# Choice of PSUM bank for the early query-stacking matmuls in a hand-synchronised AdaLN attention and MoE kernel

A Trainium2 kernel in raw Bass, reviewed for correctness before it was run.

## The reference

~~~python
import numpy as np
import jax
import jax.numpy as jnp
def _softmax(x, axis=-1):
    return jax.nn.softmax(x, axis=axis)
def _gelu(x):
    return jax.nn.gelu(x, approximate=True)
def _silu(x):
    return jax.nn.silu(x)
def _sigmoid(x):
    return jax.nn.sigmoid(x)
def _layernorm(x, axis=-1, eps=1e-05):
    m = jnp.mean(x, axis=axis, keepdims=True)
    v = jnp.var(x, axis=axis, keepdims=True)
    return (x - m) / jnp.sqrt(v + eps)
def _scatter_add(tgt, idx, src, axis=0):
    return tgt.at[idx].add(src)
def _segment_sum(src, seg, n):
    return jax.ops.segment_sum(src, seg, n)
kernel_name = 'mk_adaln_d1_jaxref_r4_22f9aa'
def setup_inputs(seed: int=0):
    np.random.seed(seed)
    _w = jnp.asarray
    def _L0_attn_setup():
        import jax, jax.numpy as jnp
        import numpy as np
        EPS = 1e-06
        ROPE_BASE = 10000.0
        def rmsnorm(x, w):
            return x * jax.lax.rsqrt(jnp.mean(x * x, axis=-1, keepdims=True) + EPS) * w
        def apply_rope(x, seq_axis_len):
            hd = x.shape[-1]
            inv_freq = 1.0 / ROPE_BASE ** (jnp.arange(0, hd, 2, dtype=jnp.float32) / hd)
            ang = jnp.arange(seq_axis_len, dtype=jnp.float32)[:, None] * inv_freq[None, :]
            cos = jnp.concatenate([jnp.cos(ang), jnp.cos(ang)], axis=-1)
            sin = jnp.concatenate([jnp.sin(ang), jnp.sin(ang)], axis=-1)
            x1, x2 = (x[..., :hd // 2], x[..., hd // 2:])
            rot = jnp.concatenate([-x2, x1], axis=-1)
            return x * cos + rot * sin
        key = jax.random.key(seed)
        ks = jax.random.split(key, 9)
        B, S, D, H = (2, 512, 512, 16)
        hd = D // H
        s = 0.02
        return {'x': jax.random.normal(ks[0], (B, S, D), dtype=jnp.float32), 'Wq': jax.random.normal(ks[1], (D, D), dtype=jnp.float32) * s, 'Wk': jax.random.normal(ks[2], (hd, D), dtype=jnp.float32) * s, 'Wv': jax.random.normal(ks[3], (hd, D), dtype=jnp.float32) * s, 'Wo': jax.random.normal(ks[4], (D, D), dtype=jnp.float32) * s, 'w_pre': jnp.ones((D,), dtype=jnp.float32), 'w_qn': jnp.ones((hd,), dtype=jnp.float32), 'w_kn': jnp.ones((hd,), dtype=jnp.float32)}
    _L0_attn_in = _L0_attn_setup()
    def _L0_ffn_setup():
        import jax, jax.numpy as jnp
        import numpy as np
        from jax import lax
        E = 64
        H = 512
        I = 176
        G = 8
        TOPK_GROUP = 4
        K = 8
        B, S = (2, 512)
        N = B * S
        CAP = 2 * N * K // E
        SCALE = 2.5
        def _route(x, router_weight, e_bias):
            logits = x.astype(jnp.float32) @ router_weight.astype(jnp.float32).T
            scores = jax.nn.sigmoid(logits)
            sc = scores + e_bias
            n = x.shape[0]
            group_scores = lax.top_k(sc.reshape(n, G, E // G), 2)[0].sum(-1)
            grp_idx = lax.top_k(group_scores, TOPK_GROUP)[1]
            group_mask = jnp.zeros((n, G), jnp.float32).at[jnp.arange(n)[:, None], grp_idx].set(1.0)
            score_mask = jnp.repeat(group_mask, E // G, axis=1)
            masked = jnp.where(score_mask > 0, sc, 0.0)
            topk_idx = lax.top_k(masked, K)[1]
            topk_w = jnp.take_along_axis(scores, topk_idx, axis=1)
            topk_w = topk_w / (topk_w.sum(-1, keepdims=True) + 1e-20)
            return (topk_idx, topk_w * SCALE)
        def _moe_experts(x, topk_idx, topk_w, w_gate, w_up, w_down):
            n = x.shape[0]
            flat_e = topk_idx.reshape(-1)
            rows = jnp.repeat(jnp.arange(n), K)
            oh = jax.nn.one_hot(flat_e, E, dtype=jnp.int32)
            pos = jnp.cumsum(oh, axis=0) - oh
            pos = jnp.take_along_axis(pos, flat_e[:, None], axis=1)[:, 0]
            valid = (pos < CAP).astype(x.dtype)
            p = jnp.minimum(pos, CAP - 1)
            buf = jnp.zeros((E, CAP, H), x.dtype).at[flat_e, p].add(x[rows] * valid[:, None])
            g = jnp.einsum('ech,ehi->eci', buf, w_gate)
            u = jnp.einsum('ech,ehi->eci', buf, w_up)
            y = jnp.einsum('eci,eih->ech', jax.nn.silu(g) * u, w_down)
            y_tok = y[flat_e, p] * (topk_w.reshape(-1) * valid)[:, None]
            return jnp.zeros((n, H), x.dtype).at[rows].add(y_tok)
        def _shared_mlp(x, sh_gate, sh_up, sh_down):
            return jax.nn.silu(x @ sh_gate) * (x @ sh_up) @ sh_down
        key = jax.random.key(seed)
        ks = jax.random.split(key, 9)
        f32 = jnp.float32
        return {'hidden_states': jax.random.normal(ks[0], (B, S, H), f32), 'router_weight': jax.random.normal(ks[1], (E, H), f32) * (2.0 / H) ** 0.5, 'e_bias': jnp.zeros((E,), f32), 'w_gate': jax.random.normal(ks[2], (E, H, I), f32) * (1.0 / H) ** 0.5, 'w_up': jax.random.normal(ks[3], (E, H, I), f32) * (1.0 / H) ** 0.5, 'w_down': jax.random.normal(ks[4], (E, I, H), f32) * (1.0 / I) ** 0.5, 'sh_gate': jax.random.normal(ks[5], (H, I), f32) * (1.0 / H) ** 0.5, 'sh_up': jax.random.normal(ks[6], (H, I), f32) * (1.0 / H) ** 0.5, 'sh_down': jax.random.normal(ks[7], (I, H), f32) * (1.0 / I) ** 0.5}
    _L0_ffn_in = _L0_ffn_setup()
    _L0_c = _w((lambda *s: np.random.randn(*s).astype(np.float32) * 0.05)(2, 512))
    _L0_wmod = _w((lambda *s: np.random.randn(*s).astype(np.float32) * 0.05)(512, 6 * 512) * 512 ** (-0.5))
    _d = {'L0_attn_x': _L0_attn_in['x'], 'L0_attn_Wq': _L0_attn_in['Wq'], 'L0_attn_Wk': _L0_attn_in['Wk'], 'L0_attn_Wv': _L0_attn_in['Wv'], 'L0_attn_Wo': _L0_attn_in['Wo'], 'L0_attn_w_pre': _L0_attn_in['w_pre'], 'L0_attn_w_qn': _L0_attn_in['w_qn'], 'L0_attn_w_kn': _L0_attn_in['w_kn'], 'L0_ffn_router_weight': _L0_ffn_in['router_weight'], 'L0_ffn_e_bias': _L0_ffn_in['e_bias'], 'L0_ffn_w_gate': _L0_ffn_in['w_gate'], 'L0_ffn_w_up': _L0_ffn_in['w_up'], 'L0_ffn_w_down': _L0_ffn_in['w_down'], 'L0_ffn_sh_gate': _L0_ffn_in['sh_gate'], 'L0_ffn_sh_up': _L0_ffn_in['sh_up'], 'L0_ffn_sh_down': _L0_ffn_in['sh_down'], 'L0_c': _L0_c, 'L0_wmod': _L0_wmod}
    _x0 = _d['L0_attn_x']
    _d['L0_attn_x'] = jax.random.normal(jax.random.fold_in(jax.random.key(seed), 1), (2, 1024, 512), dtype=_x0.dtype)
    del _x0
    return _d
def reference(L0_attn_x, L0_attn_Wq, L0_attn_Wk, L0_attn_Wv, L0_attn_Wo, L0_attn_w_pre, L0_attn_w_qn, L0_attn_w_kn, L0_ffn_router_weight, L0_ffn_e_bias, L0_ffn_w_gate, L0_ffn_w_up, L0_ffn_w_down, L0_ffn_sh_gate, L0_ffn_sh_up, L0_ffn_sh_down, L0_c, L0_wmod):
    def _L0_attn_ref(x, Wq, Wk, Wv, Wo, w_pre, w_qn, w_kn):
        import jax, jax.numpy as jnp
        import numpy as np
        EPS = 1e-06
        ROPE_BASE = 10000.0
        def rmsnorm(x, w):
            return x * jax.lax.rsqrt(jnp.mean(x * x, axis=-1, keepdims=True) + EPS) * w
        def apply_rope(x, seq_axis_len):
            hd = x.shape[-1]
            inv_freq = 1.0 / ROPE_BASE ** (jnp.arange(0, hd, 2, dtype=jnp.float32) / hd)
            ang = jnp.arange(seq_axis_len, dtype=jnp.float32)[:, None] * inv_freq[None, :]
            cos = jnp.concatenate([jnp.cos(ang), jnp.cos(ang)], axis=-1)
            sin = jnp.concatenate([jnp.sin(ang), jnp.sin(ang)], axis=-1)
            x1, x2 = (x[..., :hd // 2], x[..., hd // 2:])
            rot = jnp.concatenate([-x2, x1], axis=-1)
            return x * cos + rot * sin
        B, S, D = x.shape
        H = 16
        hd = D // H
        scale = hd ** (-0.5)
        q = (x @ Wq.T).reshape(B, S, H, hd).transpose(0, 2, 1, 3)
        k = x @ Wk.T
        v = x @ Wv.T
        q = apply_rope(q, S)
        k = apply_rope(k, S)
        q = rmsnorm(q, w_qn)
        k = rmsnorm(k, w_kn)
        scores = jnp.einsum('bhqd,bkd->bhqk', q, k) * scale
        causal = jnp.tril(jnp.ones((S, S), dtype=bool))
        scores = jnp.where(causal, scores, jnp.finfo(scores.dtype).min)
        attn = jax.nn.softmax(scores, axis=-1)
        out = jnp.einsum('bhqk,bkd->bhqd', attn, v)
        out = out.transpose(0, 2, 1, 3).reshape(B, S, D)
        out = rmsnorm(out, w_pre)
        return out @ Wo.T
    def _L0_ffn_ref(hidden_states, router_weight, e_bias, w_gate, w_up, w_down, sh_gate, sh_up, sh_down):
        import jax, jax.numpy as jnp
        import numpy as np
        from jax import lax
        E = 64
        H = 512
        I = 176
        G = 8
        TOPK_GROUP = 4
        K = 8
        B, S = (2, 512)
        N = B * S
        CAP = 2 * N * K // E
        SCALE = 2.5
        def _route(x, router_weight, e_bias):
            logits = x.astype(jnp.float32) @ router_weight.astype(jnp.float32).T
            scores = jax.nn.sigmoid(logits)
            sc = scores + e_bias
            n = x.shape[0]
            group_scores = lax.top_k(sc.reshape(n, G, E // G), 2)[0].sum(-1)
            grp_idx = lax.top_k(group_scores, TOPK_GROUP)[1]
            group_mask = jnp.zeros((n, G), jnp.float32).at[jnp.arange(n)[:, None], grp_idx].set(1.0)
            score_mask = jnp.repeat(group_mask, E // G, axis=1)
            masked = jnp.where(score_mask > 0, sc, 0.0)
            topk_idx = lax.top_k(masked, K)[1]
            topk_w = jnp.take_along_axis(scores, topk_idx, axis=1)
            topk_w = topk_w / (topk_w.sum(-1, keepdims=True) + 1e-20)
            return (topk_idx, topk_w * SCALE)
        def _moe_experts(x, topk_idx, topk_w, w_gate, w_up, w_down):
            n = x.shape[0]
            flat_e = topk_idx.reshape(-1)
            rows = jnp.repeat(jnp.arange(n), K)
            oh = jax.nn.one_hot(flat_e, E, dtype=jnp.int32)
            pos = jnp.cumsum(oh, axis=0) - oh
            pos = jnp.take_along_axis(pos, flat_e[:, None], axis=1)[:, 0]
            valid = (pos < CAP).astype(x.dtype)
            p = jnp.minimum(pos, CAP - 1)
            buf = jnp.zeros((E, CAP, H), x.dtype).at[flat_e, p].add(x[rows] * valid[:, None])
            g = jnp.einsum('ech,ehi->eci', buf, w_gate)
            u = jnp.einsum('ech,ehi->eci', buf, w_up)
            y = jnp.einsum('eci,eih->ech', jax.nn.silu(g) * u, w_down)
            y_tok = y[flat_e, p] * (topk_w.reshape(-1) * valid)[:, None]
            return jnp.zeros((n, H), x.dtype).at[rows].add(y_tok)
        def _shared_mlp(x, sh_gate, sh_up, sh_down):
            return jax.nn.silu(x @ sh_gate) * (x @ sh_up) @ sh_down
        orig_shape = hidden_states.shape
        x = hidden_states.reshape(-1, H)
        topk_idx, topk_w = _route(x, router_weight, e_bias)
        moe_out = _moe_experts(x, topk_idx, topk_w.astype(x.dtype), w_gate, w_up, w_down)
        out = moe_out + _shared_mlp(x, sh_gate, sh_up, sh_down)
        return out.reshape(orig_shape)
    x = L0_attn_x
    mod = (_silu(L0_c) @ L0_wmod).reshape(L0_c.shape[0], 6, 1, -1)
    sa, ca, ga, sb, cb, gb = (mod[:, 0], mod[:, 1], mod[:, 2], mod[:, 3], mod[:, 4], mod[:, 5])
    ga = (2 * (ga >= 0) - 1) * jnp.maximum(jnp.abs(ga), 0.25)
    gb = (2 * (gb >= 0) - 1) * jnp.maximum(jnp.abs(gb), 0.25)
    h = _layernorm(x, axis=-1) * (1 + ca) + sa
    x = x + ga * _L0_attn_ref(h, L0_attn_Wq, L0_attn_Wk, L0_attn_Wv, L0_attn_Wo, L0_attn_w_pre, L0_attn_w_qn, L0_attn_w_kn)
    h = _layernorm(x, axis=-1) * (1 + cb) + sb
    x = x + gb * _L0_ffn_ref(h, L0_ffn_router_weight, L0_ffn_e_bias, L0_ffn_w_gate, L0_ffn_w_up, L0_ffn_w_down, L0_ffn_sh_gate, L0_ffn_sh_up, L0_ffn_sh_down)
    return x
_drawn_inputs = setup_inputs
def setup_inputs(seed=0):
    import zlib
    import numpy as np
    out = dict(_drawn_inputs(seed))
    spreads = {'L0_attn_w_pre': (1.0, 0.2),
     'L0_attn_w_qn': (1.0, 0.2),
     'L0_attn_w_kn': (1.0, 0.555),
     'L0_ffn_e_bias': (0.0, 0.1)}
    factors = {}
    for name, (base, spread) in spreads.items():
        noise = np.random.default_rng([zlib.crc32(name.encode()), seed]).standard_normal(out[name].shape)
        drawn = base * np.exp(spread * noise) if base else spread * noise
        out[name] = jnp.asarray(drawn.astype(out[name].dtype))
    for name, factor in factors.items():
        out[name] = (out[name] * factor).astype(out[name].dtype)
    return out
~~~

## The kernel before

This version passed the check below.

Parts that the change does not touch are left out, as marked.

~~~python
import concourse.bass as bass
from concourse import mybir
from contextlib import ExitStack
B, S, D = 2, 1024, 512
H, HD = 16, 32
P = 128
NTOK = B * S
TPB = S // P
NT = NTOK // P
KC = D // P
GH = 4
NG = H // GH
E, EI, TOPK, GROUPS, TOPG = 64, 176, 8, 8, 4
CAP = 2 * 1024 * TOPK // E
HALVES = CAP // P
ROUND_P = 1.5 * 2 ** 23 * P
ROUTED_SCALE = 2.5
LN_EPS, RMS_EPS = 1e-5, 1e-6
EXTRA = CAP
IA = 112
IB = EI - IA
NSH = NTOK // CAP
TPF = 2
NF = NT // TPF
RING = 3
EARLY = 5
SERIAL = 4
ROUND = 6
ROUNDS = (E - 2) // ROUND
CW = 256
CT = CW // P
CPB = S // CW
NCHUNK = NTOK // CW
QK = 3 * HD + 2
RT = 4
LANE = 32
X_LOADS = (0, 2), (2, 4), (4, 8), (8, 12), (12, 16)
ROUTES = ((0, 4), (4, 4), (8, 4), (12, 2), (14, 2))
NR = len(ROUTES)
PROBS = 4
LAG = 2
LN_EXP_SET = 6
OFFSET = 6
FIRST, END = -3, (NT + 2) * H + H // 2
CLOSE = NCHUNK - 1
C_ID = 0
C_COS = P
C_SIN = C_COS + TPB * HD
C_EROW = C_SIN + TPB * HD
C_TRI = C_EROW + E
NCONST = C_TRI + GROUPS * GROUPS
def build_program(nc, x, c_t, wmod, wq_t, wkv_t, wo_t, w_pre, w_qn, w_kn, router_t, e_bias,
# ... lines 53 to 55 left out
    ALU, ACT, AX = mybir.AluOpType, mybir.ActivationFunctionType, mybir.AxisListType
    ds = bass.ds
    h2_dram = nc.dram_tensor("h2_dram", [NTOK + EXTRA, D + E], f32).ap()
    acc_dram = [nc.dram_tensor(f"acc_dram{p}", [NTOK + EXTRA, D], f32).ap() for p in range(2)]
    rows_dram = nc.dram_tensor("rows_dram", [B, 4 * D], f32).ap()
    ctx = ExitStack()
    with ctx:
        def sem(name):
            return ctx.enter_context(nc.semaphore(name))
        def sb(where, name, shape, dt=f32):
            return where.enter_context(nc.sbuf_tensor(name, shape, dt))
# ... lines 67 to 114 left out
        RG = RT * GROUPS
# ... lines 116 to 158 left out
        seen = sb(att, "seen", [P, E])
        seen_b = sb(att, "seen_b", [P, E], bf16)
        steps = sb(att, "steps", [P, P, 4], f16)
        row16 = sb(att, "row16", [P, RT, TOPK], f16)
        col16 = sb(att, "col16", [P, RT, TOPK], f16)
        hot_row = sb(att, "hot_row", [P, 2, P, 4], f16)
        hot_col = sb(att, "hot_col", [P, 2, E * HALVES, 4], f16)
        found = sb(att, "found", [P, E * HALVES])
        spare = sb(att, "spare", [P, E * HALVES])
        st = sb(att, "st", [P, 4, 6])
        att.close()
        moe = ExitStack()
        gb = sb(moe, "gb", [P, B, D])
        fin_a = ExitStack()
        acc_a = sb(fin_a, "acc_a", [P, NF, TPF, D])
        fin_a.close()
        sh_gu = sb(moe, "sh_gu", [P, KC, 2 * EI])
        sh_d = sb(moe, "sh_d", [IA, 2, D])
        sh_gu_hi = sb(moe, "sh_gu_hi", [P, KC, 2 * EI], f32r)
        sh_gu_lo = sb(moe, "sh_gu_lo", [P, KC, 2 * EI], f32r)
        sh_d_hi = [sb(moe, f"sh_d_hi{b}", [P, 2, D], f32r) for b in range(B)]
        sh_d_lo = [sb(moe, f"sh_d_lo{b}", [IA, D], f32r) for b in range(B)]
        sh_gated = sh_gu[:, :, :].rearrange("p c n -> p (c n)")[:, 0:2 * D].rearrange("p (a n) -> p a n", n=D)
        fin_b = ExitStack()
        acc_b = sb(fin_b, "acc_b", [P, NF, TPF, D])
        fin_b.close()
        xg = [sb(moe, f"xg{r}", [P, HALVES, D + E]) for r in range(RING)]
        x_hi = [sb(moe, f"x_hi{p}", [P, KC, CAP], f32r) for p in range(2)]
        x_lo = [sb(moe, f"x_lo{p}", [P, KC, CAP], f32r) for p in range(2)]
        gact_a = [sb(moe, f"gact_a{p}", [IA, CAP]) for p in range(2)]
        gact_b = [sb(moe, f"gact_b{p}", [IB, CAP]) for p in range(2)]
        hid = sb(moe, "hid", [IA, 2, CAP])
        hid_hi = [sb(moe, f"hid_hi{p}", [P, 2, CAP], f32r) for p in range(2)]
        hid_lo = [sb(moe, f"hid_lo{p}", [P, 2, CAP], f32r) for p in range(2)]
        y = [sb(moe, f"y{p}", [P, HALVES, D]) for p in range(2)]
        e_gu = [sb(moe, f"e_gu{p}", [P, KC, 2 * EI]) for p in range(2)]
        e_d = [sb(moe, f"e_d{p}", [IA, 2, D]) for p in range(2)]
        e_gu_hi = [sb(moe, f"e_gu_hi{p}", [P, KC, 2 * EI], f32r) for p in range(2)]
        e_gu_lo = [sb(moe, f"e_gu_lo{p}", [P, KC, 2 * EI], f32r) for p in range(2)]
        e_d_hi = [sb(moe, f"e_d_hi{p}", [P, 2, D], f32r) for p in range(2)]
        e_d_lo = [sb(moe, f"e_d_lo{p}", [IA, D], f32r) for p in range(2)]
        slots = sb(moe, "slots", [P, E * HALVES], i32)
        weight = sb(moe, "weight", [P, E * HALVES])
        moe.close()
        ps = ctx.enter_context(nc.psum_tensor("ps", [P, 8, 512], f32))
        def pair(n):
            return ps[:, 2 * n:2 * n + 2, :]
        ga, sbias, cscale = (mods[:, n, :, :] for n in range(3))
        ident = con[:, C_ID:C_ID + P]
        cos = con[:, C_COS:C_SIN].rearrange("p (t d) -> p t d", d=HD)
        sin = con[:, C_SIN:C_EROW].rearrange("p (t d) -> p t d", d=HD)
        erow = con[:, C_EROW:C_TRI]
        tri = con[:, C_TRI:NCONST].rearrange("p (a b) -> p a b", b=GROUPS)
        s_ct = sem("s_ct")
        s_mod_in = [sem(f"s_mod_in{m}") for m in range(2)]
        s_rows_in = [sem(f"s_rows_in{k}") for k in range(2)]
        s_con, s_small = sem("s_con"), sem("s_small")
        s_x = [sem(f"s_x{c}") for c in range(len(X_LOADS))]
        s_spare = sem("s_spare")
        s_steps = sem("s_steps")
        s_init = sem("s_init")
        s_wq, s_wkv, s_late = sem("s_wq"), sem("s_wkv"), sem("s_late")
        s_h2_out = [sem(f"s_h2_out{p}") for p in range(2)]
        s_wts, s_wts_out = sem("s_wts"), sem("s_wts_out")
        s_sh_w = sem("s_sh_w")
        s_wu = [sem(f"s_wu{p}") for p in range(2)]
        s_wd = [sem(f"s_wd{p}") for p in range(2)]
        s_xg = [sem(f"s_xg{r}") for r in range(RING)]
        s_eg = [sem(f"s_eg{r}") for r in range(RING)]
        s_added = [sem(f"s_added{p}") for p in range(2)]
        s_acc_a = [sem(f"s_acc_a{c}") for c in range(NF)]
        s_acc_b = [sem(f"s_acc_b{c}") for c in range(NF)]
        s_out = sem("s_out")
        s_blank, s_silu, s_first, s_firstv, s_cols, s_mod, s_modv, s_ready = (sem("s_" + n) for n in (
            "blank",             "silu", "first", "firstv", "cols", "mod", "modv", "ready"))
        s_zero = sem("s_zero")
        s_rows, s_rows_out, s_gates = sem("s_rows"), sem("s_rows_out"), sem("s_gates")
        (s_var, s_rstd, s_xn, s_xT, s_hT, s_q, s_qk, s_square, s_rope, s_ms, s_rr, s_parts, s_pack, s_packT, s_mm,
         s_max, s_nmax, s_st, s_qT) = (sem("s_" + n) for n in (
             "var", "rstd", "xn", "xT", "hT", "q", "qk", "square", "rope", "ms", "rr", "parts", "pack", "packT", "mm",
             "max", "nmax", "st", "qT"))
        s_sc, s_exp, s_mask, s_pv, s_on, s_div = (sem("s_" + n) for n in ("sc", "exp", "mask", "pv", "on", "div"))
        s_rec, s_t2, s_hi2 = (sem("s_" + n) for n in ("rec", "t2", "hi2"))
        s_kv, s_kve, s_exr, s_posr = (sem("s_" + n) for n in ("kv", "kve", "exr", "posr"))
        s_gb = sem("s_gb")
        s_pack_k, s_qp = sem("s_pack_k"), sem("s_qp")
        (s_oss, s_oms, s_orstd, s_at, s_atd, s_var2, s_rstd2, s_h2, s_h2t, s_h2T, s_lg, s_ex, s_sel,
         s_pos) = (sem("s_" + n) for n in (
             "oss", "oms", "orstd", "at", "atd", "var2", "rstd2", "h2", "h2t", "h2T", "lg", "ex", "sel",
             "pos"))
        s_hot_row, s_hot_col, s_hot, s_place, s_found, s_slots = (sem("s_" + n) for n in (
            "hot_row", "hot_col", "hot", "place", "found", "slots"))
        s_T, s_xa, s_xd, s_gu, s_act, s_hidden, s_hh, s_hid, s_dn, s_ya, s_yd = (sem("s_e" + n) for n in (
            "T", "xa", "xd", "gu", "act", "hidden", "hh", "hid", "dn", "ya", "yd"))
        s_guh, s_gul, s_dh, s_dl, s_shh, s_shl, s_shg = (sem("s_" + n) for n in (
            "guh", "gul", "dh", "dl", "shh", "shl", "shg"))
        s_fin = sem("s_fin")
        s_yfree = sem("s_yfree")
        s_step = sem("s_step")
        def hold(eng, semaphore, value):
            eng.wait_ge(semaphore, value)
            eng.sem_inc(s_step, 1)
        def accumulator(e):
            return e % 2 if e < E - SERIAL else 1
        def adds_before(e, a):
            return sum(accumulator(k) == a for k in range(e))
        def xtile(t):
            return xres[:, t, :]
        def rows(b, tile):
            return tile[:, ds(b, 1), :].rearrange("p a n -> p (a n)")
        S_BANK, PV_BANK, Z_BANK, MAX_BANK, T_BANK = 0, 2, 3, 4, 7
        MAX_BANKS = 3
        def heads_in(width):
            return min(GH, 512 // width)
        def pieces(i):
            width = (i + 1) * P
            if width <= 512:
                return H // heads_in(width)
            return H + H // heads_in(width - 512)
        def pieces_before(t):
            return sum(pieces(k % TPB) for k in range(t))
        def pieces_at(i, h):
            width = (i + 1) * P
            if width <= 512:
                k = heads_in(width)
                return [(h // k, h, k, 0, width)] if h % k == 0 else []
            k = heads_in(width - 512)
            found = [(h + h // k, h, 1, 0, 512)]
            if h % k == k - 1:
                found.append((h + h // k + 1, h + 1 - k, k, 512, width))
            return found
        def max_view(n, heads, width):
            bank = ps[:, MAX_BANK + n % MAX_BANKS, :].rearrange("p (a k) -> p a k", a=heads)
            return bank[:, :, 0:width]
        def keys(q):
            return CT * (q % CPB + 1)
        def steps_before(q):
            return sum(NG * keys(k) for k in range(q))
        def steps_at(m, lag=0):
            found = []
            for q in range(NCHUNK):
                start = (CT * q + CT) * H + OFFSET + lag
                for n in range(NG * keys(q)):
                    if start + n * CT * H // (NG * keys(q)) == m:
                        found.append((q, n // keys(q), n % keys(q)))
            return found
        def step_of(q, g, kt):
            return steps_before(q) + g * keys(q) + kt
        def masks_before(q, g, kt):
            return (q * NG + g) * CT + (kt - (keys(q) - CT))
        def first_query(q, kt):
            return max(0, kt - (keys(q) - CT)) * P
        def wide_units(n):
            return n - 2 * steps_before(CLOSE)
        def unit_bank(n):
            bank = S_BANK + n % 2 if wide_units(n) < 0 else (S_BANK, S_BANK + 1, MAX_BANK, MAX_BANK + 1)[wide_units(n) % 4]
            return ps[:, bank, :].rearrange("p (a k) -> p a k", a=2)
        WARM = {"first": 22, ("row", 0): 2, ("row", 1): 6, ("column", 0): 1, ("key_value", 0): 7, ("query", 0): 3, ("turn_x", 1): 4, ("key_value", 1): 6, ("query", 1): 3, ("turn_x", 2): 5, ("pack", 0): 6, ("pack_keys", 0): 4, ("row_max", 0): 7, ("query", 2): 3, ("turn_x", 3): 4, ("key_value", 2): 3, ("pack", 1): 2, ("pack_keys", 1): 4, ("row_max", 1): 7, ("stack", 0): 2, ("query", 3): 1, ("key_value", 3): 4, ("pack", 2): 2, ("pack_keys", 2): 4}
        MOD_AT, ROWS_AT = (2, 3, 4, 5), (6, 7, 8)
        STATS = ((0, 2), (2, 4), (4, 8), (8, 12), (12, 16))
        STATS_AT = 10, 4 * H + 4, 8 * H + 4
        def route_of(t):
            return next(r for r, (begin, n) in enumerate(ROUTES) if begin <= t < begin + n)
        COUNTED, ROUTED = 23, 33
        def route_at(r, n):
            if r < 2:
                return (RT * r + 8) * H + 6 + n // 2 + (1 if n >= COUNTED else 0)
            begin = (NT, NT + 2)[r - 2] * H + (6, -2)[r - 2]
            return begin + n // 4 if n < COUNTED else begin + 7 + (n - COUNTED) // 4
        COUNT_AT = (NT // 2 + 1) * H + 1, (NT // 2 + 5) * H + 1, route_at(2, 0) + 6, route_at(3, 0) + 6
        COUNT_BANK = Z_BANK, Z_BANK, MAX_BANK + 2, MAX_BANK + 2, Z_BANK
        HOT, HOT_LAST = (25, 36, 47, 57), (17, 20, 23, 26)
        PLACE, PLACE_LAST = (28, 39, 50, 60), (19, 22, 25, 28)
        def hot_at(t):
            return (RT * (t // RT) + 8) * H + (HOT if t < 2 * RT else HOT_LAST)[t % RT]
        def place_at(t):
            return (RT * (t // RT) + 8) * H + (PLACE if t < 2 * RT else PLACE_LAST)[t % RT]
        Z_AFTER = {RT + 1: 1, RT + 2: 3, RT + 3: 4, 2 * RT + 1: 5, 2 * RT + 2: 7, 2 * RT + 3: 8}
        def place_bank(t):
            bank = Z_BANK if t < 2 * RT else MAX_BANK + 2 if t < CT * CLOSE else MAX_BANK + 1
            return ps[:, bank, 0:E * HALVES]
        def finish(q):
            return (CT * q + 4) * H
        def gram_bank(q):
            return Z_BANK if q < CLOSE else T_BANK
        def tile_bank(t):
            return {CT * CLOSE - 1: T_BANK, CT * CLOSE + 1: MAX_BANK + 1}.get(t, Z_BANK)
        AT = {"normalise": -42, "turn_x": -38, "modulate": -37, "project_kv": -28, "project_q": -26,
              "key_value_out": -27, "query_out": -23, "squares": -22, "rotate": -15, "head_rms": -11, "split": -9,
              "second_high": -8, "pack": -4, "pack_keys": -3, "pack_out": -4, "keys_out": -3, "end_max": 16,
              "stack": 16, "stack_out": 16}
        CHUNK_AT = {"gram": 11, "mean_square": 11, "row_rms": 12}
        FIRST_AT = {"project": 12, "residual": 16, "rstd": 18, "shift": 21, "turn": 23, "rows": 23, "logits": 25,
                    "out": 25}
        SECOND_AT = {"project": 26, "residual": 27, "rstd": 29, "shift": 30, "turn": 35, "rows": 35, "logits": 36,
                     "out": 37}
        CLOSE_FIRST_AT = {"project": 13, "residual": 18, "rstd": 20, "shift": 22, "turn": 24, "rows": 25,
                          "logits": 26, "out": 26}
        CLOSE_SECOND_AT = {"project": 15, "residual": 18, "rstd": 20, "shift": 22, "turn": 25, "rows": 27,
                           "logits": 27, "out": 30}
        STACK_IN_Z, STACK_STEP = 4, 1
        def stack_due(m):
            found = []
            for t in range(NT):
                n, rest = divmod(m - AT["stack"] - t * H, STACK_STEP if t < STACK_IN_Z else 1)
                if rest == 0 and 0 <= n < NG:
                    found.append((t, n))
            return found
        def stack_bank(t):
            return Z_BANK if t < STACK_IN_Z else T_BANK
        def due(m, part, steps=1):
            found = [(*divmod(m - AT[part] - n, H), n) for n in range(steps)]
            return [(t, n) for t, rest, n in found if rest == 0 and 0 <= t < NT]
        def chunk_due(m, part):
            return [q for q in range(CLOSE) if m - finish(q) == CHUNK_AT[part]]
        def tile_due(m, part, steps=1):
            found = []
            for q in range(CLOSE):
                tables = (FIRST_AT, SECOND_AT) if q < CLOSE - 1 else (CLOSE_FIRST_AT, CLOSE_SECOND_AT)
                for j, table in enumerate(tables):
                    n = m - finish(q) - table[part]
                    if 0 <= n < steps:
                        found.append((CT * q + j, n))
            return found
        def gate_bank(n, p):
            return 0 if isinstance(n, int) and n < EARLY else p
        block = ctx.enter_context(nc.Block())
        @block.sync
        def _(sp):
            sp.dma_start(ct_s[:, :, :], c_t).then_inc(s_ct, 16)
            wv = wmod.rearrange("(c p) n -> p c n", p=P)
            xv = x.rearrange("(t p) n -> p t n", p=P)
            def load_x(c):
                tiles = slice(*X_LOADS[c])
                sp.dma_start(xres[:, tiles, :], xv[:, tiles, :]).then_inc(s_x[c], 16)
            load_x(0)
            for m in range(2):
                sp.dma_start(wmod_a[:, :, m * D:(m + 1) * D], wv[:, :, m * D:(m + 1) * D]).then_inc(s_mod_in[m], 16)
            sp.dma_start(wq[:, :, :], wq_t).then_inc(s_wq, 16)
            load_x(1)
            load_x(2)
            for k in range(2):
                cols = slice(2 * k * D, 2 * (k + 1) * D)
                sp.dma_start(wmod_b[:, :, cols], wv[:, :, 2 * D:6 * D][:, :, cols]).then_inc(s_rows_in[k], 16)
            for c in range(3, len(X_LOADS)):
                load_x(c)
            sp.dma_start(wo[:, :, :], wo_t).then_inc(s_late, 16)
            sp.dma_start(rw[:, :, :], router_t).then_inc(s_late, 16)
            sp.dma_start(spare[:, :], slot_init).then_inc(s_spare, 16)
            sp.dma_start(steps[:, :, :], numbers).then_inc(s_steps, 16)
            sp.wait_ge(s_rows, 1)
            for n in range(4):
                sp.dma_start(rows_dram[:, n * D:(n + 1) * D], mod_rows[LANE * n:LANE * n + B, :]).then_inc(s_rows_out, 16)
            sp.wait_ge(s_rows_out, 64)
            for b in range(B):
                sp.dma_start(mods[:, :, b, :], rows_dram[b, 0:3 * D].rearrange("(n d) -> n d", d=D).unsqueeze(0)
                             .to_broadcast([P, 3, D])).then_inc(s_gates, 16)
            sp.wait_ge(s_zero, 1)
            def store_weights(r):
                sp.wait_ge(s_wts, r + 1)
                sp.dma_start(h2_dram[r * RT * P:(r + 1) * RT * P, D:D + E].rearrange("(t p) e -> p t e", p=P),
                             wts[:, :, :]).then_inc(s_wts_out, 16)
            zeros = h2[:, :, :].rearrange("p a n -> p (a n)")
            sp.dma_start(h2_dram[NTOK:NTOK + EXTRA, :].rearrange("(t p) n -> p t n", p=P),
                         zeros[:, 0:D + E].unsqueeze(1).to_broadcast([P, EXTRA // P, D + E])).then_inc(s_init, 16)
            for p in range(2):
                sp.dma_start(acc_dram[p].rearrange("(t p) n -> p t n", p=P),
                             zeros[:, 0:D].unsqueeze(1).to_broadcast([P, (NTOK + EXTRA) // P, D])).then_inc(s_init, 16)
            def load_shared(n):
                for p in range(2):
                    sp.wait_ge(s_h2_out[p], 16 * (n + 1))
                for h in range(HALVES):
                    sp.dma_start(xg[n % RING][:, h, 0:D], h2_dram[n * CAP + h * P:n * CAP + (h + 1) * P, 0:D])\
                      .then_inc(s_xg[n % RING], 16)
            for t in range(CT * CLOSE):
                if t == CT * (CLOSE - 1):
                    sp.wait_ge(s_mm, pieces_before(NT))
                    sp.wait_ge(s_sc, 2 * steps_before(CLOSE))
                    for b in range(B):
                        sp.dma_start(gb[:, b, :], rows_dram[b, 3 * D:4 * D].unsqueeze(0).to_broadcast([P, D])).then_inc(s_gb, 16)
                    sp.dma_start(sh_gu[:, :, :], sh_gate_up).then_inc(s_sh_w, 16)
                    sp.dma_start(sh_d[:, 0, :], sh_down[0:IA, :]).then_inc(s_sh_w, 16)
                    sp.dma_start(sh_d[0:IB, 1, :], sh_down[IA:EI, :]).then_inc(s_sh_w, 16)
                    for n in range(RING):
                        load_shared(n)
                sp.wait_ge(s_h2, t + 1)
                sp.dma_start(h2_dram[t * P:(t + 1) * P, 0:D], h2[:, t % 2, :]).then_inc(s_h2_out[t % 2], 16)
                if t % RT == 0 and t:
                    store_weights(t // RT - 1)
            def load_up(e, p):
                sp.dma_start(e_gu[p][:, :, :], gate_up[ds(e, 1), :, :, :].rearrange("a p c n -> p (a c) n"))\
                  .then_inc(s_wu[p], 16)
            def load_down(e, p):
                sp.dma_start(e_d[p][:, 0, :], w_down[ds(e, 1), 0:IA, :].rearrange("a i n -> (a i) n"))\
                  .then_inc(s_wd[p], 16)
                sp.dma_start(e_d[p][0:IB, 1, :], w_down[ds(e, 1), IA:EI, :].rearrange("a i n -> (a i) n"))\
                  .then_inc(s_wd[p], 16)
            sp.wait_ge(s_sc, 2 * steps_before(NCHUNK))
            sp.wait_ge(s_T, RING)
            load_shared(RING)
            sp.wait_ge(s_pv, steps_before(NCHUNK) // 2)
            sp.wait_ge(s_at, NT)
            for p in range(2):
                load_up(p, p)
                load_down(p, p)
            for n in range(RING + 1, NSH):
                sp.wait_ge(s_T, n)
                load_shared(n)
            with sp.Fori(0, E // 2 - 1) as i:
                for p in range(2):
                    e = i * 2 + p
                    sp.wait_ge(s_gul, e + 1)
                    load_up(e + 2, p)
                    sp.wait_ge(s_dl, e + 1)
                    load_down(e + 2, p)
            av = [acc_dram[p][0:NTOK, :].rearrange("(t p) n -> p t n", p=P) for p in range(2)]
            sp.wait_ge(s_added[0], 16 * HALVES * adds_before(E, 0))
            for c in range(NF):
                sp.dma_start(acc_a[:, c, :, :], av[0][:, TPF * c:TPF * c + TPF, :]).then_inc(s_acc_a[c], 16)
            sp.wait_ge(s_added[1], 16 * HALVES * adds_before(E, 1))
            for c in range(NF):
                sp.dma_start(acc_b[:, c, :, :], av[1][:, TPF * c:TPF * c + TPF, :]).then_inc(s_acc_b[c], 16)
            sp.wait_ge(s_out, 16 * NF)
        @block.gpsimd
        def _(pool):
            def inv_sqrt(dst, src, n):
                return pool.tensor_tensor(dst, src, mhalf[:, 0:n], ALU.pow)
            pool.memset(h2[:, :, :], 0.0).then_inc(s_zero, 1)
            def tiles_rstd(k):
                tiles = slice(*STATS[k])
                pool.wait_ge(s_var, k + 1)
                inv_sqrt(rstd[:, tiles], ve[:, tiles], STATS[k][1] - STATS[k][0])
                pool.drain()
                pool.tensor_tensor(center[:, tiles], center[:, tiles], rstd[:, tiles], ALU.mult).then_inc(s_rstd, 1)
            tiles_rstd(0)
            tiles_rstd(1)
            def head_rms(t):
                pool.wait_ge(s_ms, t + 1)
                inv_sqrt(rr[:, :], ms[:, :], H + 1).then_inc(s_rr, 1)
            def tile_rstd(t):
                slot = t % 2
                pool.wait_ge(s_var2, t + 1)
                inv_sqrt(rstd2[:, slot:slot + 1], ve2[:, slot:slot + 1], 1).then_inc(s_rstd2, 1)
            def causal(q, g, kt):
                n = step_of(q, g, kt)
                pool.wait_ge(s_exp, 2 * n + 2)
                at = first_query(q, kt)
                tile = probs[:, n % PROBS, :, at:at + P]
                pool.affine_select(out=tile, in_=tile, compare_op=ALU.is_ge, fill=0.0, base=0,
                                   pattern=[[0, GH], [1, P]], channel_multiplier=-1).then_inc(s_mask, 1)
            def row_rms(q):
                pool.wait_ge(s_oms, q + 1)
                inv_sqrt(orstd[:, q % 2, :], oms[:, :], CT).then_inc(s_orstd, 1)
            for m in range(FIRST * H, END):
                for q, g, kt in steps_at(m):
                    if kt >= keys(q) - CT:
                        causal(q, g, kt)
                for q in chunk_due(m, "row_rms"):
                    row_rms(q)
                for tile, _ in tile_due(m, "rstd"):
                    tile_rstd(tile)
                for tile, _ in due(m, "head_rms"):
                    head_rms(tile)
                for k, at in enumerate(STATS_AT, 2):
                    if m == at + STATS[k][1] - STATS[k][0] + 1:
                        tiles_rstd(k)
            row_rms(CLOSE)
            for t in (CT * CLOSE, CT * CLOSE + 1):
                tile_rstd(t)
            for p in range(2):
                pool.wait_ge(s_h2_out[p], 16 * (NT // 2))
            pool.wait_ge(s_slots, 1)
            pool.wait_ge(s_wts_out, 16 * NR)
            pool.wait_ge(s_init, 48)
            def gather(e):
                r = (e + NSH) % RING
                pool.wait_ge(s_xd, e + NSH - RING + 1)
                for h in range(HALVES):
                    at = e * HALVES + h
                    pool.indirect_dma_start(
                        out=xg[r][:, h, :], out_offset=None, in_=h2_dram,
                        in_offset=bass.IndirectOffsetOnAxis(ap=slots[:, at:at + 1], axis=0)).then_inc(s_eg[r], 16)
            def add_rows(e):
                a = accumulator(e)
                if e >= 2:
                    pool.wait_ge(s_added[accumulator(e - 2)], 16 * HALVES * adds_before(e - 1, accumulator(e - 2)))
                pool.sem_inc(s_yfree, 1)
                if e and accumulator(e - 1) == a:
                    pool.wait_ge(s_added[a], 16 * HALVES * adds_before(e, a))
                pool.wait_ge(s_ya, e + NSH + 1)
                pool.wait_ge(s_yd, e + NSH + 1)
                for h in range(HALVES):
                    at = e * HALVES + h
                    pool.indirect_dma_start(
                        out=acc_dram[a], out_offset=bass.IndirectOffsetOnAxis(ap=slots[:, at:at + 1], axis=0),
                        in_=y[e % 2][:, h, :], in_offset=None, compute_op=ALU.add).then_inc(s_added[a], 16)
            for e in range(RING + 1):
                gather(e)
            for e in range(E):
                if e + RING + 1 < E:
                    gather(e + RING + 1)
# ... lines 560 to 811 left out
        def _(pe):
# ... lines 813 to 823 left out
            def project_kv(t, cc):
                if cc == 0:
                    keep_warm(("key_value", t))
                    pe.wait_ge(s_hT, t + 1)
                    if 2 <= t < STACK_IN_Z + 3:
                        pe.wait_ge(s_packT, t - 1)
                    if t >= STACK_IN_Z + 3:
                        pe.wait_ge(s_qT, (t - 2) * NG)
                last = pe.matmul(ps[:, T_BANK, 0:2 * HD], hT[:, cc, :], wkv[:, cc, :], start=(cc == 0),
# ... lines 833 to 875 left out
            def stack(t, q4):
                keep_warm(("stack", t))
                if q4 == 0:
                    pe.wait_ge(s_nmax, t + 1)
                    pe.wait_ge(s_hi2, t + 1)
                    if t == 0:
                        pe.wait_ge(s_rows, 1)
                    if t >= STACK_IN_Z:
                        pe.wait_ge(s_packT, min(t + 2, NT))
                else:
# ... lines 886 to 920 left out
            def gram(q):
                pe.wait_ge(s_div, (q + 1) * NG)
                if q == 0:
                    pe.wait_ge(s_qT, STACK_IN_Z * NG)
                if q:
                    pe.wait_ge(s_ex, CT * q)
# ... lines 927 to 1697 left out
def kernel(**inputs):
# ... lines 1699 to 1729 left out
    args = [nc.dram_tensor(f"in_{n}", v.shape, mybir.dt.from_np(v.dtype), kind="ExternalInput").ap()
            for n, v in arrays.items()]
    out = nc.dram_tensor("out", (NTOK, D), mybir.dt.float32, kind="ExternalOutput").ap()
# ... lines 1733 to 1736 left out
~~~

## The change

The attention pipeline stacks each tile's queries by head group through one PSUM bank. For the first few tiles it uses `Z_BANK`, which is still free at that point, and for later tiles it uses `T_BANK`, shared in turn with the projections and the pack transposes. The change sets `STACK_IN_Z` from 4 to 3, so tile 3 moves to `T_BANK` and `Z_BANK` is free one tile earlier for the first chunk's Gram step. The waits in `project_kv`, `stack` and `gram` are written in terms of the same constant and follow it.

~~~diff
--- before.py
+++ after.py
@@ -355,9 +355,9 @@
         CLOSE_FIRST_AT = {"project": 13, "residual": 18, "rstd": 20, "shift": 22, "turn": 24, "rows": 25,
                           "logits": 26, "out": 26}
         CLOSE_SECOND_AT = {"project": 15, "residual": 18, "rstd": 20, "shift": 22, "turn": 25, "rows": 27,
                            "logits": 27, "out": 30}
-        STACK_IN_Z, STACK_STEP = 4, 1
+        STACK_IN_Z, STACK_STEP = 3, 1
         def stack_due(m):
             found = []
             for t in range(NT):
                 n, rest = divmod(m - AT["stack"] - t * H, STACK_STEP if t < STACK_IN_Z else 1)
~~~

## The check

The check is the build for the chip, then a run in the instruction-level simulator with its race detector on. The run must end, and the outputs must be finite and agree with the reference within bounds. The ways it can end:

A. it passes
B. a data race: two accesses to the same memory (SBUF, PSUM or DRAM) that nothing orders, a PSUM bank conflict among them
C. a semaphore race: a wait that different increments can meet, or an increment or clear that is not ordered with a wait and can change what the wait sees
D. deadlock or hang: instructions wait on each other for ever, whether the build finds the cycle, the simulator stops, or the run times out
E. NaN or inf turns up in an output or on the way
F. wrong values: finite, but they differ from the reference by more than the check allows
G. a read of memory that was never written or still holds another tile's data, or an access out of bounds
H. the build refuses the kernel: no space, an operand or instruction that the hardware rules do not allow, or a check of the builder such as low-precision accumulation
I. the chip stops the program with an error

## The review, before the run

The constant reaches five places in the code shown: `stack_due`, `stack_bank`, and the waits in `project_kv`, `stack` and `gram`. `STACK_STEP` is 1, so `stack_due` returns the same schedule as before. Only tile 3's bank and a few waits change.

**T_BANK order around tile 3.** With H = 16, the `AT` table gives these PE steps:
- `pack(4)` and `pack_keys(4)` are at 60 and 61.
- `stack(3, 0..3)` is at 64 to 67.
- `project_kv(6)` starts at 6·16−28 = 68.
- `project_q(6)` is at 70, `turn_x(7)` at 74 and `pack(5)` at 76.

So `stack(3)` falls between the evacuation of pack 4 and the projection for tile 6.

**Entry into T_BANK.** `if t >= STACK_IN_Z: pe.wait_ge(s_packT, min(t + 2, NT))` now applies at t = 3 and waits for 5. That covers packs 0 to 4, and pack 4 is the last before step 64. `keys_out(4)` is at step 61 and needs nothing from `stack(3)`, so this wait adds no cycle.

**Exit from T_BANK.** `project_kv(6)` now takes the branch `t >= STACK_IN_Z + 3` and waits for `s_qT` ≥ 4·4 = 16. That is the evacuation of all four groups of tile 3. Stack tile 4 has not been issued yet, so no later increment can fill the count. Tiles 2 to 5 keep the `s_packT` wait of t−1. Their stack predecessors, up to tile 2, are still in `Z_BANK`. Tiles from 7 on are unchanged.

**Orderings removed.** `project_kv(6)` no longer waits for `s_packT` 5 itself, but `stack(3, 0)` has waited for it earlier on the same engine. `gram(0)` now waits for `s_qT` 12 instead of 16. It runs at 64+11 = 75, after `project_kv(6)` has already waited for 16. Every earlier PE ordering therefore survives.

**Z_BANK.** Its stack users are now tiles 0 to 2, twelve evacuations, which matches `STACK_IN_Z * NG` = 12. From the step tables shown, the next user is `gram(0)` at 75. The count and place work starts beyond step 128. The wait on `s_rows` at t = 0 is unchanged.

**Groups within tile 3.** The body after `else:` is hidden. It must serialise groups in one bank, and the same path already serves tiles 4 to 15 in `T_BANK`.

**Deadlock.** The new wait at step 68 depends on `stack_out(3, 3)`, scheduled at 67. Tile 11 is the close comparison: it has the same position in its batch (11 % 8 = 3), the same widths and pieces, and the same place relative to a two-key-tile chunk. It already ran in `T_BANK` before the change under the same formulas. Nothing suggests that tile 3 closes a cycle that tile 11 avoids.

**PSUM collision.** The Trainium skill's PSUM page treats any two engines on one bank and quadrant as a collision, reads included. The chain `s_packT` 5, stack, `s_qT` 16, `project_kv(6)` keeps each reader finished before the next writer, provided `s_packT` covers both pack evacuations. The steady state already relies on that.

**Space, shapes, numerics.** No allocation, operand or dtype changes, and both banks have the same geometry. The values should be the same. `keep_warm` has no entry for tile 3's stack, and its entries for other work fall before step 64.

**Least trusted place.** The hidden bodies of `stack` and its evacuation could hold a literal tied to four early tiles, or name the bank without calling `stack_bank`. The visible code uses the constant consistently, which makes this unlikely.

Chances: A 92%, B 3%, C 1%, D 2%, E 0.3%, F 1%, G 0.3%, H 0.2%, I 0.2%.

Forecast: A.

## The result

The version passed the check.

## An earlier try

An earlier version of this change deadlocked:

~~~text
DeadlockException: Deadlock detected!
simulate(): machine quiescent with 56 timeline(s) still parked — deadlock:
  core 0 I-1703: parked on SemWait { wait: SyncWait { sync_type: semaphore, id: 183, ant_name: Some("s_sc"), wait_mode: sem_ge_imm, wait_value: Some(1), wait_reg: None }, receive_overhead_ns: 8 }
  core 0 I-1705: parked on DeviceAcquire { device: Engine { engine: Activation, component: WAIT_STAGE }, role: OTHER, parts: DeviceParts { mask: 65535, mode: 0 } }
  core 0 I-1707: parked on DeviceAcquire { device: Engine { engine: Activation, component: WAIT_STAGE }, role: OTHER, parts: DeviceParts { mask: 65535, mode: 0 } }
  core 0 I-1709: parked on DeviceAcquire { device: Engine { engine: Activation, component: WAIT_STAGE }, role: OTHER, parts: DeviceParts { mask: 65535, mode: 0 } }
  core 0 I-1711: parked on DeviceAcquire { device: Engine { engine: Activation, component: WAIT_STAGE }, role: OTHER, parts: DeviceParts { mask: 65535, mode: 0 } }
  core 0 I-258: parked on SemWait { wait: SyncWait { sync_type: semaphore, id: 184, ant_name: Some("s_exp"), wait_mode: sem_ge_imm, wait_value: Some(2), wait_reg: None }, receive_overhead_ns: 35 }
[cut]
~~~

From that version to this one:

~~~diff
--- before.py
+++ after.py
@@ -350,19 +350,19 @@
         CHUNK_AT = {"gram": 11, "mean_square": 11, "row_rms": 12}
         FIRST_AT = {"project": 12, "residual": 16, "rstd": 18, "shift": 21, "turn": 23, "rows": 23, "logits": 25,
                     "out": 25}
         SECOND_AT = {"project": 26, "residual": 27, "rstd": 29, "shift": 30, "turn": 35, "rows": 35, "logits": 36,
                      "out": 37}
         CLOSE_FIRST_AT = {"project": 13, "residual": 18, "rstd": 20, "shift": 22, "turn": 24, "rows": 25,
                           "logits": 26, "out": 26}
         CLOSE_SECOND_AT = {"project": 15, "residual": 18, "rstd": 20, "shift": 22, "turn": 25, "rows": 27,
                            "logits": 27, "out": 30}
-        STACK_IN_Z, STACK_STEP = 4, 2
+        STACK_IN_Z, STACK_STEP = 3, 1
         def stack_due(m):
             found = []
             for t in range(NT):
                 n, rest = divmod(m - AT["stack"] - t * H, STACK_STEP if t < STACK_IN_Z else 1)
                 if rest == 0 and 0 <= n < NG:
                     found.append((t, n))
             return found
         def stack_bank(t):
             return Z_BANK if t < STACK_IN_Z else T_BANK
~~~

## Why

The version passed, so the build ended, the run ended, the race detector found nothing and the outputs agreed with the reference. The change moves one thing, tile 3's query stacking, from `Z_BANK` to `T_BANK`. With H = 16, `AT["stack"]` puts `stack(t, n)` at trip 16t + 16 + n. Tile 3 therefore stacks at trips 64 to 67.

**Entry to T_BANK.** The previous users of the bank are the packs of tile 4, at trips 60 and 61. `pe.wait_ge(s_packT, min(t + 2, NT))` now runs for t = 3 and asks for 5, which is packs 0 to 4. Pack 4 comes earlier in PE order, so PE does not wait for work that only PE could still issue. A bound left at tile 4 would have left `stack(3, 0)` without this wait of its own (not run).

**Exit from T_BANK.** `project_kv(6)` starts at trip 68, one trip after `stack(3, 3)`. The branch `if t >= STACK_IN_Z + 3:` now includes tile 6 and waits for `s_qT` at (6 − 2)·4 = 16, all evacuations of tiles 0 to 3. Tile 4 stacks from trip 80, so nothing later can fill that count. The margin is one trip. If tile 3 were spread at two trips per group, its last group would fall at trip 70, behind a projection on the same engine that waits for it. That would be a hang (not run). `STACK_STEP if t < STACK_IN_Z else 1` prevents it by spreading only the tiles in `Z_BANK`.

**Exit from Z_BANK.** `gram(0)` at trip 75 waits for `pe.wait_ge(s_qT, STACK_IN_Z * NG)`, now 12, which is tiles 0 to 2 and exactly the stack users left in that bank. PE has already waited for 16 at trip 68, so no older ordering is lost.

**The earlier try.** It differed only in `STACK_IN_Z, STACK_STEP = 4, 2`. The kernel before, at 4 and 1, passed. Going from step 1 to step 2 was therefore enough to deadlock, and the bank boundary was not needed for it.

The report shows a wait on `s_sc` for 1, with Activation instructions queued at the wait stage, and a wait on `s_exp` for 2. The second value matches `pool.wait_ge(s_exp, 2 * n + 2)` at n = 0. Scores come first, then exponentials, then masks, so these are downstream waiters. PE had not completed even the first score.

Step 2 puts tile 0's groups at trips 16, 18, 20 and 22, and tile 1's at 32, 34, 36 and 38. `OFFSET` places the first step of chunk 0 at trip 38 with no lag. At step 1 tile 1 is done by trip 35. One reading is that the first score stood before `stack(1, 3)` on PE and waited for it. Another is that the evacuating engine kept its own `"stack_out"` schedule and waited too early for a group, ahead of work PE needed.

**Not settled.** The PE waiter is cut from the report and the bodies of the score, the evacuation and the trip loop are left out, so neither reading is proved. No run shown combined boundary 3 with step 2. The hidden evacuation code is vouched for only by the pass.

## On a chip

No chip run is shown. The Trainium skill's PSUM page says the hardware neither arbitrates nor stalls when two engines touch one bank and quadrant, but raises an error and can return wrong data. The hand-over of `T_BANK` at trips 64 to 68 therefore rests on `s_packT` and `s_qT` being signalled when the evacuations complete, which the simulator's pass supports but a chip has not confirmed.

## The review in hindsight

The forecast was right. The deciding step was the count at the exit from `T_BANK`: `stack(3)` at trips 64 to 67, `project_kv(6)` at 68, and a wait for 16 that only tiles 0 to 3 can meet. The entry count of 5 and the note that `gram(0)` loses nothing by asking for 12 closed the other two places.

One argument was thinner than the rest. The deadlock paragraph leaned on tile 11 having run in `T_BANK` in the same position. That is a good comparison, but tile 3 runs close to the start of the pipeline. The direct argument on PE's side, that each changed PE wait depends on PE work issued in an earlier trip, was already available from the review's own trip numbers; the order on the evacuating engine stays in the hidden code. It also would have shown how small the margin is, one trip, and why `stack_due` spreads only tiles below `STACK_IN_Z`.

The review dismissed `STACK_STEP` in one sentence because it is 1 here. That is correct for this version, and the earlier try shows that this constant was the sensitive one.

## What to carry to other kernels

When one constant moves work from one PSUM bank to another, list the user before and the user after in each bank, and check that each wait's count covers every evacuation of the user before and cannot be filled by a later one. Then place the waits in the issue order of the engine: any work of that same engine that a wait depends on, directly or through another engine, must already be issued, and the engines in between need the same check. Check a change of pacing as carefully as a change of bank, since here step 2 deadlocked where step 1 passed with the same banks.
